# A change to a kernel

A Trainium2 kernel in raw Bass. Each change is traced through the code before it is run; then its result is given, and at the end why.

## The inputs

From the reference program:

~~~python
kernel_name = 'mk_adaln_attn_ffn_d1_seqx_r8_ba4d8b'
~~~

The reference program's inputs, by name, type and shape:

~~~text
x: float32 [8, 128, 512]
itok_B_0_23: int32 [8]
itok_B_4_50: int32 [8]
L0_cond_W: float32 [512, 512]
L0_cond_b: float32 [512]
L0_cond_lora_As: float32 [32, 512, 16]
L0_cond_lora_Bs: float32 [32, 16, 512]
L0_attn_scales_q: float32 [4, 4096]
L0_attn_scales_k: float32 [4, 1024]
L0_attn_scales_v: float32 [4, 1024]
L0_attn_scales_o: float32 [32, 512]
L0_attn_qw_q: int32 [512, 4096]
L0_attn_qw_k: int32 [512, 1024]
L0_attn_qw_v: int32 [512, 1024]
L0_attn_qw_o: int32 [4096, 512]
L0_cond2_A: float32 [64, 512, 16]
L0_cond2_B: float32 [64, 16, 512]
L0_ffn_gamma: float32 [512]
L0_ffn_beta: float32 [512]
L0_ffn_w1: float32 [512, 512]
L0_ffn_b1: float32 [512]
L0_ffn_w3: float32 [512, 512]
L0_ffn_b3: float32 [512]
~~~

## The kernel

This version passes the check below. Parts that the changes do not touch are left out, as marked.

~~~python
import concourse.bass as bass
from concourse import mybir
from contextlib import ExitStack
import numpy as np
F32 = mybir.dt.float32
F32R = mybir.dt.float32r
BF16 = mybir.dt.bfloat16
F16 = mybir.dt.float16
I32 = mybir.dt.int32
ALU = mybir.AluOpType
ACT = mybir.ActivationFunctionType
AX = mybir.AxisListType
P = 128
B = 8
D = 512
T = B * P
C = D // P
NH, NKV = 32, 8
REP = NH // NKV
R = 16
HALF = T // 2
HB = B // 2
ZERO = 8.0
SCALE = float(1.0 / np.sqrt(np.float32(P)))
# ... lines 25 to 27 left out
HALF_MAGIC = MAGIC + 26112.0
QMAX = 127.0
# ... lines 30 to 36 stand in the diff
    inv = (np.float32(1.0) / np.power(np.float32(10000.0), np.arange(0, P, 2, dtype=np.float32) / np.float32(P)))
    ang = (np.arange(P, dtype=np.float32)[None, :] * inv.astype(np.float32)[:, None]).astype(np.float32)
    t[:, K_COS:K_COS + P] = np.concatenate([np.cos(ang), np.cos(ang)], 0)
    t[:, K_SIN:K_SIN + P] = np.concatenate([-np.sin(ang), np.sin(ang)], 0)
    t[:, K_TRI:K_TRI + P] = np.where(np.arange(P)[:, None] >= np.arange(P)[None, :], 0.0, MASKED)
    t[:, K_ONE:K_ONE + P] = 1.0
# ... lines 43 to 48 stand in the diff
    const_dram = nc.inline_tensor(shape_constants(), name="shape_constants").ap()
    ctx = ExitStack()
    with ctx:
        ctx.enter_context(nc.allow_non_contiguous_dma(reason="a bias of 512 values, one per partition"))
        def sb(name, shape, dt=F32):
            return ctx.enter_context(nc.sbuf_tensor(name, shape, dt))
        def sem(name):
            return ctx.enter_context(nc.semaphore(name))
        consts = sb("consts", [P, K_END])
        ident, ones = consts[:, K_ID:K_ID + P], consts[:, K_ONE:K_ONE + P]
        tri = consts[:, K_TRI:K_TRI + P]
        cos, sin = consts[:, K_COS:K_COS + P], consts[:, K_SIN:K_SIN + P]
# ... lines 61 to 66 stand in the diff
        lora_parity = sb("lora_parity", [P, 2])
        accT = sb("accT", [P, C, T])
# ... lines 69 to 76 left out
        wo_i = sb("wo_i", [P, 2, D], I32)
        wo = sb("wo", [P, 2, D], F32R)
        stage = sb("stage", [P, 4, HALF])
        kT = sb("kT", [P, T])
        qT = sb("qT", [P, 2, T])
        v_now = sb("v_now", [P, B, P])
        raw_q = sb("raw_q", [P, 2, HALF])
# ... lines 84 to 87 left out
        rope_c = sb("rope_c", [P, 2, HALF])
        rope_s = sb("rope_s", [P, 2, HALF])
        probs = sb("probs", [P, 2, 2, HALF])
        probsT = sb("probsT", [P, 2, HALF])
        so_cols = sb("so_cols", [P, NH, C])
        so_now = sb("so_now", [P, 2, C])
        sc_cols = sb("sc_cols", [P, NH + 2 * NKV, C])
# ... lines 95 to 99 left out
        ffT = sb("ffT", [P, 2, C, D], BF16)
        ff_scale = sb("ff_scale", [P, 2, C])
        ff_inv = sb("ff_inv", [P, 2, C])
        ff_row = sb("ff_row", [P, 2, D])
        rows = sb("rows", [P, 3, D])
        w_q = sb("w_q", [P, 4, D], BF16)
# ... lines 106 to 115 stand in the diff
        x_nat = eight
# ... lines 117 to 123 stand in the diff
        w_rounded = [w_q[:, k, :] for k in range(4)] + [y_qT[:, m, k, :, :].rearrange("p c n -> p (c n)") for m in range(2) for k in range(2)]
        diag = probsT[:, :, :]
# ... lines 126 to 143 stand in the diff
        pair = [ctx.enter_context(nc.psum_tensor(f"pair{n}", [P, 2, HALF], F32)) for n in range(3)]
        flow = [ctx.enter_context(nc.psum_tensor(f"flow{n}", [P, HALF], F32)) for n in range(2)]
        banks = [pair[n // 2][:, n % 2, :] for n in range(6)] + [flow[0][:, :], flow[1][:, :]]
        d_const, d_la, d_na, d_bias = sem("d_const"), sem("d_la"), sem("d_na"), sem("d_bias")
        d_w = [sem(f"d_w{n}") for n in range(C)]
        d_x = [sem(f"d_x{b}") for b in range(B)]
        d_tables = sem("d_tables")
        d_ids = sem("d_ids")
        d_sc, d_rows = sem("d_sc"), sem("d_rows")
# ... lines 153 to 164 left out
        lowT_done, lowT_kept = sem("lowT_done"), sem("lowT_kept")
# ... lines 166 to 168 left out
        step_done, act_drained, dve_drained = sem("step_done"), sem("act_drained"), sem("dve_drained")
        swapped_q, swapped_k = sem("swapped_q"), sem("swapped_k")
        q_cos, q_sin, q_roped = sem("q_cos"), sem("q_sin"), sem("q_roped")
# ... lines 172 to 176 left out
        exp_done, inv_done, probs_done = sem("exp_done"), sem("inv_done"), sem("probs_done")
        probsT_done, probsT_kept = sem("probsT_done"), sem("probsT_kept")
        pv_done, ctx_kept, ctx_split = sem("pv_done"), sem("ctx_kept"), sem("ctx_split")
# ... lines 180 to 188 stand in the diff
        top_found = [sem("y1_top_found"), sem("y2_top_found")]
        rounded = [sem("y1_rounded"), sem("y2_rounded")]
        yT_done = [sem("y1T_done"), sem("y2T_done")]
        yT_kept = [sem("y1T_kept"), sem("y2T_kept")]
# ... lines 193 to 199 stand in the diff
                  [(Q, 0), (O, 1), (Q, 1), (Q, 2), (Q, 3), (K, 2), (O, 2), (O, 3), (K, 3), (O, 0)],
                  [(Q, 0), (O, 1), (Q, 1), (Q, 2), (Q, 3), (V, 0), (V, 1), (O, 2), (O, 3), (V, 2), (O, 0)],
                  [(Q, 0), (O, 1), (Q, 1), (Q, 2), (Q, 3), (V, 3), (O, 2), (O, 3), (O, 0)]]
        STEPS = [(h, s) for h in range(REP) for s in PERIOD[h]]
        SKIPPED = 3
        def present(h, s, first, last):
            if first and h == 0 and s[0] == O and s[1] > 0:
                return False
            return not (last and (s[0] in (K, V) or s[0] == Q and h >= 2))
        def by_act(s):
            return s[0] != O and s[1] == 0
        def pair_of(h, s, last=False):
# ... lines 212 to 222 left out
        def drains_by(g, h, s, first, last):
            act = by_act(s)
            if h < 0:
                later = [t for t in PERIOD[h][PERIOD[h].index(s) + 1:] if by_act(t) == act]
                return ACT_GROUP * g - len(later) if act else DVE_GROUP * g - (SKIPPED + len(later))
            mine = [t for t in STEPS if present(*t, first, last) and by_act(t[1]) == act]
            done = mine.index((h, s)) + 1
            if first:
                return done
            return ACT_GROUP * g + done if act else DVE_GROUP * g + (done - SKIPPED)
# ... lines 233 to 240 left out
        STEPS_LOOP = steps_by(NKV - 1, REP - 1, (O, 0), False, True)
        DRAINS_LOOP = drains_by(NKV - 1, REP - 1, (O, 0), False, True)
        Q_PAIRS = [pair[2], pair[1], pair[0], pair[2]]
        V_PAIRS = [pair[1], pair[0], pair[2], pair[1]]
# ... lines 245 to 250 stand in the diff
        LOW_ORDER = [2 * q + j for j in range(2) for q in range(HB)]
        def two_seqs(q):
            return slice(2 * q * P, (2 * q + 2) * P)
        SCALED = [banks[0], banks[2], banks[4], banks[6], banks[0], banks[2], banks[0], banks[2]]
        RESID = [banks[3], banks[7]] + [banks[4]] * (B - 2)
        LATE_OUT = 4
        def turned_rows(m, b):
            return banks[3 if m and b < B - 1 else 1][:, 0:C * P // 2].bitcast(F16)
# ... lines 259 to 284 left out
        def flat(ap):
            return ap.rearrange("p f n -> p (f n)")
        def scale_slot(kind, n=0):
            return {K: 2, V: 3}.get(kind, n % 2)
        def seq(b):
            return slice(b * P, (b + 1) * P)
# ... lines 291 to 296 left out
        def _(sp):
# ... lines 298 to 302 left out
            for b in range(B):
# ... lines 304 to 306 left out
                sp.dma_start(lB[lora_place(b), :],
                             lora_b[bass.ds(ia, 1), :, :].rearrange("a r o -> (a r) o")).then_inc(d_la, 16)
            def load_kv(g):
                wait(sp, wk_made, g)
                wait(sp, wv_made, g)
                for j, (w, landed) in enumerate(((qw_k, d_wk), (qw_v, d_wv))):
                    sp.dma_start(wkv_i[:, j, :, :], w[:, bass.ds(g * P, P)].rearrange("(c p) n -> p c n", p=P)).then_inc(landed, 16)
            def load_q(g):
                wait(sp, wq_made, REP * g)
                sp.dma_start(wq_i[:, :, :], qw_q[:, bass.ds(g * REP * P, REP * P)].rearrange("(c p) n -> p c n", p=P)).then_inc(d_wq, 16)
            def load_output(g, h):
                m = REP * g + h
                wait(sp, wo_made, m - 1)
                sp.dma_start(wo_i[:, h % 2, :], qw_o[bass.ds(m * P, P), :]).then_inc(d_wo[h % 2], 16)
            load_kv(0)
# ... lines 322 to 328 stand in the diff
            load_output(0, 0)
            load_output(0, 1)
            def swap_half(kind, u, f, *before):
                into, done = (swap_k, early_swap_k) if kind == K else (swap_q, early_swap_q)
                for w in before:
                    sp.wait_ge(*w)
                sp.wait_ge(early_added, 3 * u + 3)
                for a, b in ((0, P // 2), (P // 2, 0)):
                    sp.dma_start(into[a:a + P // 2, f, :], early_home(kind, f)[b:b + P // 2, :]).then_inc(done, 16)
            def swap(into, source, done):
                for a, b in ((0, P // 2), (P // 2, 0)):
                    sp.dma_start(into[a:a + P // 2, :, :], source[b:b + P // 2, :, :]).then_inc(done, 16)
# ... lines 341 to 382 left out
        def _(pool):
# ... lines 384 to 428 left out
            def body(g, first, last):
                for h in range(REP):
# ... lines 431 to 472 left out
                    if not (first and h == 0):
                        if not (first and h == 1):
                            pool.wait_ge(dve_drained, drains_by(g, h - 1, (O, 3), first, last))
                        pool.tensor_copy(so_now[:, h % 2:h % 2 + 1, :], so_cols[:, bass.ds(n, 1), :]).then_inc(so_set, 1)
# ... lines 477 to 492 left out
                        copy_scale((h + 1) % 2, n + 3, q_scale_set)
# ... lines 494 to 503 stand in the diff
            def add_residual(b):
                pool.wait_ge(ff_scaled[1], b + 1)
                pool.wait_ge(res_kept, b + 1)
                pool.tensor_tensor(y_out[b], probs[:, 0, b % 2, :], resid[b], ALU.add).then_inc(out_made, 1)
# ... lines 508 to 520 left out
        def _(act):
# ... lines 522 to 579 left out
            def early(kind, u, f, n=0):
                act.wait_ge(early_proj, 4 * u + 1)
                act.activation(early_home(kind, f), early_bank(u, 0), ACT.Copy,
                               scale=sc_now[:, scale_slot(kind, n), 0:1]).then_inc(early_first, 1)
            def early_wide(kind, u, into, n=0):
                act.wait_ge(early_proj, 4 * u + 1)
                act.activation(flat(raw(kind)[:, :, :]), flat(into[:, :, :]), ACT.Copy,
                               scale=sc_now[:, scale_slot(kind, n), 0:1]).then_inc(early_first, 1)
            def exps(n, f, bank):
                act.wait_ge(negmax_done, 2 * n + f + 1)
                for b in range(HB):
                    e = act.activation(probs[:, 0, f, seq(b)], bank[:, seq(b)], ACT.Exp,
                                       bias=negmax[:, f, b:b + 1], accum_out=rowsum[:, f, b:b + 1])
# ... lines 593 to 617 left out
            for m in range(2):
                act.wait_ge(ffrow_done, m + 1)
                act.activation(ff_row[:, m, :], banks[2 + m], ACT.Copy).then_inc(ffrow_kept, 1)
# ... lines 621 to 626 left out
            act.wait_ge(early_swap_q, 64)
            early_wide(V, 5, V_PAIRS[0])
# ... lines 629 to 636 stand in the diff
            def body(g, first, last):
                for h in range(REP):
                    n = REP * g + h
                    def drain_first(kind, n):
                        act.wait_ge(step_done, steps_by(g, h, (kind, 0), first, last))
                        act.activation(flat(raw(kind)[:, :, :]), flat(pair[pair_of(h, (kind, 0), last)][:, :, :]), ACT.Copy,
                                       scale=sc_now[:, scale_slot(kind, h), 0:1]).then_inc(act_drained, 1)
                    def keep_turned(f):
                        act.wait_ge(probsT_done, 2 * n + f + 1)
                        act.activation(probsT[:, f, :], flow[f][:, :], ACT.Copy).then_inc(probsT_kept, 1)
                    def keep_values(turned, f):
                        act.wait_ge(vT_done, 2 * turned + f + 1)
                        act.activation(v_now[:, HB * f:HB * f + HB, :], per_seq(flow[f][:, :]), ACT.Copy).then_inc(v_kept, 1)
                    def seed_mask(f):
                        if not seeded(h, last):
                            return
                        act.wait_ge(ctx_split, 2 * n + f + 1)
# ... lines 654 to 697 left out
                        keep_values(g + 1, 0)
                    if not (first and h == 0):
# ... lines 700 to 717 stand in the diff
            def keep_residual(b):
                act.wait_ge(resT_done, b + 1)
                act.activation(resid[b], RESID[b], ACT.Copy).then_inc(res_kept, 1)
            def keep_yT(m, b):
                act.wait_ge(yT_done[m], b + 1)
                act.activation(y_qT[:, m, b % 2, :, :], turned_rows(m, b).rearrange("p (c n) -> p c n", c=C),
                               ACT.Copy, bias=-HALF_ZERO).then_inc(yT_kept[m], 1)
            def round_rows(m, b):
                act.wait_ge(top_found[m], b + 1)
                src = y_g[:, b % 2, :] if m else y_ln[b]
                act.activation(y_tmp[m][:, b % 2, :], src, ACT.Identity, bias=magic,
                               scale=y_inv[:, m, b:b + 1]).then_inc(rounded[m], 1)
# ... lines 730 to 783 left out
        def _(dve):
            own = [0]
            def link(ins):
                own[0] += 1
                ins.then_inc(dve_own, 1)
                dve.wait_ge(dve_own, own[0])
# ... lines 790 to 792 left out
            def find_scale(k):
                m, c = k // C, k % C
                src, scale, inv = w_nat[k], ff_scale[:, m, c:c + 1], ff_inv[:, m, c:c + 1]
# ... lines 796 to 860 left out
            def early_wide(kind, u, pairs, n=0, then=None):
                into = flat(raw(kind)[:, :, :])
                dve.wait_ge(early_first, u + 1)
                for j in range(1, C):
# ... lines 865 to 867 left out
                    dve.scalar_tensor_tensor(out=into, in0=flat(pairs[j][:, :, :]), scalar=sc_now[:, scale_slot(kind, n), j:j + 1],
                                             in1=into, op0=ALU.mult, op1=ALU.add).then_inc(early_added, 1)
                    if then:
                        then(j)
            def maxima(n, f, last_head=False):
                dve.wait_ge(scores_done, 2 * n + f + 1)
                dve.tensor_reduce(negmax[:, f, :], per_seq(score_bank(f, last_head)), AX.X, ALU.max, negate=True).then_inc(negmax_done, 1)
# ... lines 875 to 880 left out
            early_groups(Q, 3, 1)
# ... lines 882 to 887 stand in the diff
                    def inverse(f):
                        dve.wait_ge(exp_done, 2 * n + f + 1)
                        dve.reciprocal(rowinv[:, f, :], rowsum[:, f, :]).then_inc(inv_done, 1)
                    def drain(kind, j):
                        if not present(h, (kind, j), first, last):
                            return
                        dve.wait_ge(step_done, steps_by(g, h, (kind, j), first, last))
                        if j == 1:
                            dve.wait_ge(act_drained, drains_by(g, 0 if kind == K else h, (kind, 0), first, last))
                        else:
                            at = {(K, 2): 0, (K, 3): 1, (V, 2): 2, (V, 3): 2}.get((kind, j), h)
                            dve.wait_ge(dve_drained, drains_by(g, at, (kind, j - 1), first, last))
                        into = flat(raw(kind)[:, :, :])
                        dve.scalar_tensor_tensor(out=into, in0=flat(pair[pair_of(h, (kind, j), last)][:, :, :]),
                                                 scalar=sc_now[:, scale_slot(kind, h), j:j + 1], in1=into,
                                                 op0=ALU.mult, op1=ALU.add).then_inc(dve_drained, 1)
                    def add_output(c):
# ... lines 905 to 909 left out
                        if not (first and (h == 0 or h == 1 and c > 0)):
                            dve.wait_ge(dve_drained, drains_by(g, h - 1, (O, c), first, last))
                        a = accT[:, c, :]
                        dve.scalar_tensor_tensor(out=a, in0=flat(pair[pair_of(h, (O, c), last)][:, :, :]),
                                                 scalar=so_now[:, (h if c == 0 else h - 1) % 2, c:c + 1],
                                                 in1=a, op0=ALU.mult, op1=ALU.add).then_inc(dve_drained, 1)
                    def split_context(f):
                        dve.wait_ge(ctx_kept, 2 * n + f + 1)
                        dve.tensor_tensor(ctx_lo[:, h % 2, half[f]], flow[f][:, :], ctx_hi[:, h % 2, half[f]],
                                          ALU.subtract).then_inc(ctx_split, 1)
# ... lines 920 to 926 left out
                    for j in range(1, C):
# ... lines 928 to 933 stand in the diff
                    if h == 2:
# ... lines 935 to 941 left out
                    if not (last and h == 3):
# ... lines 943 to 950 stand in the diff
                        drain(K, 3)
                    if h == 2:
                        drain(V, 2)
                    add_output(0)
# ... lines 955 to 994 stand in the diff
                    dve.wait_ge(gelu_done, b + 1)
# ... lines 996 to 998 left out
                link(dve.tensor_reduce(top, y_g[:, b % 2, :] if m else y_ln[b], AX.X, ALU.max, apply_absolute_value=True))
                link(dve.tensor_scalar(y_scale[:, m, b:b + 1], top, 1.0 / QMAX, TINY, ALU.mult, ALU.max))
                dve.reciprocal(y_inv[:, m, b:b + 1], y_scale[:, m, b:b + 1]).then_inc(top_found[m], 1)
            def scale_product(m, b):
# ... lines 1003 to 1008 left out
                dve.scalar_tensor_tensor(out=out, in0=layer_bank(m, b), scalar=y_scale[:, m, b:b + 1],
                                         in1=ff_row[:, m, :], op0=ALU.mult, op1=ALU.mult).then_inc(ff_scaled[m], 1)
# ... lines 1011 to 1059 left out
        def _(pe):
# ... lines 1061 to 1064 left out
            def turn_x(b, bank):
                pe.wait_ge(d_x[b], 16)
                for c in range(C):
                    mm = pe.transpose(bank[:, seq(c)], x_nat[b][:, seq(c)], ident)
                mm.then_inc(xT_done, 1)
            def lora_rows():
                for c in range(C):
                    tokens = accT[:, c, :].rearrange("p (j b n) -> p b j n", j=2, b=HB)
                    for q in range(HB):
                        mm = pe.matmul(banks[4][STRIPS[q], 0:2 * P].rearrange("p (j n) -> p j n", j=2), lA[:, c, STRIPS[q]],
# ... lines 1075 to 1077 left out
            for o in range(C):
                turn_x(o, banks[o])
                pe.wait_ge(d_w[o], 16)
                for c in range(C):
                    mm = pe.transpose(banks[4 + o][:, seq(c)], W_nat[o][:, seq(c)], ident)
# ... lines 1083 to 1108 left out
            def linear_lora(f):
                pe.wait_ge(u_kept, 1)
                for s in range(HB):
                    wait(pe, strips_done, C * (HB * f + s))
                    for o in range(C):
                        q = (o + s) % HB
                        mm = pe.matmul(linear_bank(C * f + o)[:, seq(q)], lB[STRIPS[q], seq(o)], uT[STRIPS[q], seq(f)],
# ... lines 1116 to 1148 left out
            def scores(f, par, bank, masked=False):
                if not masked:
                    pe.matmul(bank, ident_b[:, :], on_each_seq(tri_b[:, :]), start=True, stop=False)
                for b in range(HB):
                    t = seq(HB * f + b)
                    mm = pe.matmul(bank[:, seq(b)], qT[:, par, t], kT[:, t], start=False, stop=(b == HB - 1), skip_group_check=masked)
                mm.then_inc(scores_done, 1)
            def turn_values(f, bank):
                for b in range(HB):
                    mm = pe.transpose(bank[:, seq(b)], raw_v[:, f, seq(b)], ident)
                mm.then_inc(vT_done, 1)
            def double_step(into, w, upper, lower):
                for f in range(2):
                    pe.matmul(into[:, f, :], w, upper[:, half[f]], start=True, stop=False)
                    mm = pe.matmul(into[:, f, :], w, lower[:, half[f]], start=False, stop=True)
                mm.then_inc(step_done, 1)
            def early_wide(kind, j, into):
                w = wkv[:, 1, j, :] if kind == V else wq[:, 1, j, :]
                for f in range(2):
                    pe.matmul(into[:, f, :], w, h_hi[:, j, half[f]], start=True, stop=False)
                    mm = pe.matmul(into[:, f, :], w, h_lo[:, j, half[f]], start=False, stop=True)
# ... lines 1170 to 1201 left out
            pe.wait_ge(d_na, 16 * 2 * B)
            for c in range(C):
                mm = pe.transpose(banks[7][:, seq(c)], nB[:, seq(c)], ident)
            mm.then_inc(lowT_done, 1)
            pe.wait_ge(wv_made, 1)
            for j in range(3):
                pe.wait_ge(early_added, 13 + j)
# ... lines 1209 to 1218 stand in the diff
            scores(1, 0, score_bank(1, False))
# ... lines 1220 to 1226 stand in the diff
                    def free_pair(kind, j):
                        before = before_on_pair(h, (kind, j), first, last)
                        if before is not None:
                            drained = act_drained if by_act(before[1]) else dve_drained
                            pe.wait_ge(drained, drains_by(g, *before, first, last))
                        elif pair_of(h, (kind, j), last) == 2:
# ... lines 1233 to 1253 left out
                    def turn_probs(f):
# ... lines 1255 to 1257 left out
                        for b in range(HB):
                            mm = pe.transpose(flow[f][:, seq(b)], probs[:, 0, f, seq(b)], ident)
                        mm.then_inc(probsT_done, 1)
                    def context(f):
# ... lines 1262 to 1264 left out
                        for b in range(HB):
                            mm = pe.matmul(flow[f][:, seq(b)], v_now[:, HB * f + b, :], probsT[:, f, seq(b)],
                                           start=(b == 0), stop=(b == HB - 1), skip_group_check=True)
                        mm.then_inc(pv_done, 1)
                    def values_ahead(f):
                        if h == 3 and not last:
                            if f == 0:
                                pe.wait_ge(dve_drained, drains_by(g, h, (V, 3), first, last))
                            pe.wait_ge(ctx_split, 2 * n + f + 1)
                            turn_values(f, flow[f])
                    def scores_ahead(f):
                        if last and h == 3:
                            return
                        if h == 3:
                            pe.wait_ge(v_kept, 2 * g + 2 + f + 1)
                            pe.wait_ge(k_roped, 2 * g + 2 + f + 1)
                        elif last and h == 2:
                            pe.wait_ge(dve_drained, drains_by(g, 1, (O, 3), first, last))
                        else:
                            pe.wait_ge(mask_seeded, 2 * SEEDED * g + 2 * h + f + 1)
                        pe.wait_ge(q_roped, 2 * n + 2 + f + 1)
                        scores(f, (h + 1) % 2, score_bank(f, last and h == 2), seeded(h, last))
                    project(Q, 0)
                    output(1)
                    project(Q, 1)
                    project(Q, 2)
                    if not last:
# ... lines 1292 to 1298 stand in the diff
                        turn_probs(1)
                        context(0)
# ... lines 1301 to 1308 left out
                        project(V, 0)
                        project(V, 1)
# ... lines 1311 to 1316 stand in the diff
                    if not (last and h >= 2):
                        output(3)
# ... lines 1319 to 1330 left out
                        scores_ahead(1)
            over_groups(pe, body)
# ... lines 1333 to 1351 stand in the diff
            def scaled_pair(p):
                pe.wait_ge(ln_done, 4 * p - 6)
                scaled_product(2 * p)
                scaled_product(2 * p + 1)
# ... lines 1356 to 1366 stand in the diff
                mm.then_inc(resT_done, 1)
            def turn_rows(m, b):
                if m == 0 and b == 0:
                    pe.wait_ge(half_made, 1)
                pe.wait_ge(rounded[m], b + 1)
                if m == 1 and b == B - 1:
                    pe.wait_ge(yT_kept[0], B)
                elif b >= 1:
                    pe.wait_ge(yT_kept[m], b)
                elif m == 1:
                    pe.wait_ge(res_kept, 1)
                for c in range(C):
                    mm = pe.transpose(turned_rows(m, b)[:, seq(c)], rounded_rows(m, b)[:, seq(c)], ident_h[:, :])
                mm.then_inc(yT_done[m], 1)
            def layer(m, b):
# ... lines 1382 to 1390 left out
                for c in range(C):
# ... lines 1392 to 1401 stand in the diff
                pe.matmul(banks[1], ident_b[:, :], ffT[:, 0, 0, :], start=True, stop=True)
# ... lines 1403 to 1459 left out
~~~

## The check

Each version is built for the chip and then run in the instruction-level simulator with its race detector on. The run must end, and the outputs must be finite and agree with the reference within bounds. A version can fail by a data race, a semaphore race, a deadlock, NaN or inf, wrong values, a read of memory that it has not written, or a refusal by the build. The simulator fills memory that was never written with NaN and refuses most reads of bytes that still belong to an earlier tile.

## Change 1, to the kernel above

~~~diff
--- before.py
+++ after.py
@@ -30,7 +30,8 @@
 EPS = 1e-5
 TINY = 1e-8
 K_ID, K_COS, K_SIN, K_TRI, K_ONE, K_BLK = 0, P, 2 * P, 3 * P, 4 * P, 5 * P
-K_MAG, K_PAR, K_END = K_BLK + B, K_BLK + B + 1, K_BLK + B + 3
+K_MAG, K_PAR = K_BLK + B, K_BLK + B + 1
+K_STR, K_END = K_PAR + 2, K_PAR + 6
 def shape_constants():
     t = np.zeros((P, K_END), np.float32)
     t[:, K_ID:K_ID + P] = np.eye(P, dtype=np.float32)
@@ -43,6 +44,7 @@
     t[:, K_BLK:K_BLK + B] = np.arange(P)[:, None] // R == np.arange(B)[None, :]
     t[:, K_MAG] = HALF_MAGIC
     t[:, K_PAR:K_PAR + 2] = np.arange(P)[:, None] // R % 2 == np.arange(2)[None, :]
+    t[:, K_STR:K_STR + 4] = np.arange(P)[:, None] // (2 * R) == np.arange(4)[None, :]
     return t
 def build(nc, x, ids_a, ids_b, W, bias, lora_a, lora_b, sc_q, sc_k, sc_v, sc_o, qw_q, qw_k, qw_v, qw_o,
           low_a, low_b, gamma, beta, w1, b1, w3, b3, out):
@@ -61,6 +63,7 @@
         low_mask = consts[:, K_BLK:K_BLK + B]
         magic = consts[:, K_MAG:K_MAG + 1]
         parity = consts[:, K_PAR:K_PAR + 2]
+        in_strip = consts[:, K_STR:K_STR + 4]
         ident_b = sb("ident_b", [P, P], BF16)
         ident_h = sb("ident_h", [P, P], F16)
         tri_b = sb("tri_b", [P, P], BF16)
@@ -106,10 +109,9 @@
         y_qT = sb("y_qT", [P, 2, 2, C, P], BF16)
         WT = sb("WT", [P, C, D])
         low_bT = sb("low_bT", [P, C, P])
-        low_aT = sb("low_aT", [P, D])
+        low_nat = sb("low_nat", [P, C, P])
+        low_gram = sb("low_gram", [P, P])
         low_gT = sb("low_gT", [P, D])
-        low_sum = sb("low_sum", [P, 2])
-        squares = sb("squares", [P, HB])
         b3_col = sb("b3_col", [P, C])
         v_flat = v_now[:, :, :].rearrange("p b n -> p (b n)")
         eight = [stage[:, b, :] for b in range(4)] + [raw_v[:, 0, :], raw_v[:, 1, :], v_flat[:, 0:D], v_flat[:, D:2 * D]]
@@ -117,7 +119,6 @@
         W_nat = [raw_q[:, 0, :], raw_q[:, 1, :], raw_k[:, 0, :], raw_k[:, 1, :]]
         lA = qT[:, 0, 0:C * P].rearrange("p (c n) -> p c n", c=C)
         lB = qT[:, 0, C * P:C * P + D]
-        nA = qT[:, 1, 0:C * P].rearrange("p (c n) -> p c n", c=C)
         nB = qT[:, 1, C * P:C * P + D]
         uT = raw_v[:, 0, 0:2 * P]
         w_nat = [probs[:, i, j, :] for i in range(2) for j in range(2)] + [swap_q[:, 0, :], swap_q[:, 1, :], swap_k[:, 0, :], swap_k[:, 1, :]]
@@ -126,18 +127,17 @@
         sc_nat = rope_c[:, 0, :]
         so_nat = rope_c[0:NH, 1, :]
         k_turned = probs[:, 1, :, :]
-        low_h = kT[:, 0:2 * P]
+        low_h, low_m = kT[:, 0:2 * P], kT[:, 2 * P:4 * P]
+        tail_o = raw_q[:, :, :].rearrange("p f n -> p (f n)")
         q_flat = qT[:, :, :].rearrange("p a (b i) -> p (a b) i", i=D)
         y_ln = eight
         resid = [q_flat[:, b, :] for b in range(4)] + [WT[:, b, :] for b in range(4)]
         y_tmp, y_h, y_g = (raw_q, raw_k), rope_c, rope_s
         y_out = [t[:, f, :] for t in (probsT, swap_q, swap_k, probs[:, 1, :, :]) for f in range(2)]
         ids = sb("ids", [1, 2, B], I32)
-        stats = sb("stats", [P, B, 6])
-        moments = sb("moments", [P, B, 2])
         var = sb("var", [P, B])
         std = sb("std", [P, B])
-        rstd = sb("rstd", [P, 3, B])
+        rstd = sb("rstd", [P, 2, B])
         y_max = sb("y_max", [P, 2, B])
         y_scale = sb("y_scale", [P, 2, B])
         y_inv = sb("y_inv", [P, 2, B])
@@ -180,9 +180,11 @@
         mask_seeded = sem("mask_seeded")
         blank_made = sem("blank_made")
         so_set, mask_made, table_set = sem("so_set"), sem("mask_made"), sem("table_set")
-        lowh_done, lowh_kept, low_done = sem("lowh_done"), sem("lowh_kept"), sem("low_done")
-        low_summed, low_mean, low_centred, low_scaled = sem("low_summed"), sem("low_mean"), sem("low_centred"), sem("low_scaled")
-        squares_done = sem("squares_done")
+        lowh_done, lowh_kept, low_scaled = sem("lowh_done"), sem("lowh_kept"), sem("low_scaled")
+        low_summed, low_centred, low_turned = sem("low_summed"), sem("low_centred"), sem("low_turned")
+        gram_done, gram_kept = sem("gram_done"), sem("gram_kept")
+        lowm_done, lowm_kept, squares_done = sem("lowm_done"), sem("lowm_kept"), sem("squares_done")
+        tail_kept, tail_added = sem("tail_kept"), sem("tail_added")
         var_done, std_done, ln_done = sem("var_done"), sem("std_done"), sem("ln_done")
         scaled_done, b3_added = sem("scaled_done"), sem("b3_added")
         resT_done, res_kept = sem("resT_done"), sem("res_kept")
@@ -193,7 +195,7 @@
         ff_done = [sem("ff1_done"), sem("ff2_done")]
         ff_scaled = [sem("ff1_scaled"), sem("ff2_scaled")]
         b1_added, gelu_done = sem("b1_added"), sem("gelu_done")
-        stats_done, half_made = sem("stats_done"), sem("half_made")
+        half_made = sem("half_made")
         out_made, out_late = sem("out_made"), sem("out_late")
         Q, K, V, O = "q", "k", "v", "o"
         PERIOD = [[(Q, 0), (O, 1), (Q, 1), (Q, 2), (Q, 3), (K, 0), (O, 2), (O, 3), (K, 1), (O, 0)],
@@ -245,6 +247,8 @@
         TAIL_PAIR = {1: 0, 2: 2, 3: 1}
         STRIP = 2 * R
         STRIPS = [slice(STRIP * q, STRIP * q + STRIP) for q in range(HB)]
+        LOWH_BY = [2 * HB, 3 * HB, HB, 5 * HB]
+        LOWH_ALL = 5 * HB
         def lora_place(b):
             a = STRIP * (b % HB) + R * (b // HB)
             return slice(a, a + R)
@@ -322,7 +326,7 @@
             load_q(0)
             for b in range(B):
                 ib = sp.value_load(ids[0:1, 1, b:b + 1], min_val=0, max_val=low_a.shape[0] - 1)
-                sp.dma_start(nA[:, :, b * R:(b + 1) * R],
+                sp.dma_start(low_nat[:, :, b * R:(b + 1) * R],
                              low_a[bass.ds(ib, 1), :, :].rearrange("a (c p) r -> p (a c) r", p=P)).then_inc(d_na, 16)
                 sp.dma_start(nB[b * R:(b + 1) * R, :],
                              low_b[bass.ds(ib, 1), :, :].rearrange("a r i -> (a r) i")).then_inc(d_na, 16)
@@ -494,10 +498,10 @@
                     if h == 0 and not last:
                         copy_scale(3, NH + NKV + 1 + g, v_scale_set)
             over_groups(pool, body)
-            pool.wait_ge(d_rows, 64)
-            pool.wait_ge(low_centred, 1)
-            pool.tensor_tensor(low_gT[:, :], low_aT[:, :], rows[:, 0, :], ALU.mult).then_inc(low_scaled, 1)
             pool.tensor_copy(ident_h[:, :], ident).then_inc(half_made, 1)
+            pool.wait_ge(tail_kept, 1)
+            pool.wait_ge(lowh_done, LOWH_BY[2])
+            pool.tensor_tensor(accT[:, 2, :], accT[:, 2, :], tail_o, ALU.add).then_inc(tail_added, 1)
             def add_bias(b):
                 pool.wait_ge(ff_scaled[0], b + 1)
                 pool.tensor_tensor(y_h[:, b % 2, :], y_h[:, b % 2, :], rows[:, 2, :], ALU.add).then_inc(b1_added, 1)
@@ -629,8 +633,6 @@
             dequant_q(0, 2)
             act.wait_ge(lowT_done, 1)
             act.activation(low_bT[:, :, :], banks[7].rearrange("p (c n) -> p c n", c=C), ACT.Copy).then_inc(lowT_kept, 1)
-            act.wait_ge(lowT_done, 2)
-            act.activation(low_aT[:, :], banks[6], ACT.Copy).then_inc(lowT_kept, 1)
             for f in range(2):
                 act.wait_ge(vT_done, f + 1)
                 act.activation(v_now[:, HB * f:HB * f + HB, :], per_seq(banks[4 + f]), ACT.Copy).then_inc(v_kept, 1)
@@ -700,18 +702,21 @@
                         seed_mask(0)
                     seed_mask(1)
             over_groups(act, body)
-            act.wait_ge(low_summed, 1)
-            act.activation(low_sum[:, 1:2], low_sum[:, 0:1], ACT.Copy, scale=-1.0 / D).then_inc(low_mean, 1)
-            act.wait_ge(low_mean, 1)
-            act.activation(low_aT[:, :], low_aT[:, :], ACT.Identity, bias=low_sum[:, 1:2]).then_inc(low_centred, 1)
             act.activation(std[:, 0:1], ident[:, 0:1], ACT.Sqrt).then_inc(table_set, 1)
+            def add_b3(c):
+                act.wait_ge(lowh_done, LOWH_BY[c])
+                if c == 2:
+                    act.wait_ge(tail_added, 1)
+                act.activation(accT[:, c, :], accT[:, c, :], ACT.Identity, bias=b3_col[:, c:c + 1]).then_inc(b3_added, 1)
+            act.wait_ge(so_set, NH)
+            act.wait_ge(q_cos, 2 * (NH - 1))
+            act.wait_ge(swapped_q, 32 * (NH - 1))
+            act.wait_ge(step_done, STEPS_LOOP + 2)
+            act.activation(tail_o, flat(pair[TAIL_PAIR[2]][:, :, :]), ACT.Copy, scale=so_now[:, (NH - 1) % 2, 2:3]).then_inc(tail_kept, 1)
             act.wait_ge(d_rows, 64)
-            for c in range(C):
-                act.wait_ge(lowh_done, HB * (c + 1))
-                act.activation(accT[:, c, :], accT[:, c, :], ACT.Identity, bias=b3_col[:, c:c + 1]).then_inc(b3_added, 1)
-            for k in range(HB, B):
-                act.wait_ge(low_done, k + 1)
-                act.activation((rope_c, rope_s)[k % 2][:, k // 2 % 2, :], banks[LOW_ORDER[k]], ACT.Square, accum_out=squares[:, k - HB:k - HB + 1]).then_inc(squares_done, 1)
+            add_b3(1)
+            add_b3(3)
+            add_b3(2)
             act.wait_ge(var_done, 1)
             act.activation(std[:, :], var[:, :], ACT.Sqrt).then_inc(std_done, 1)
             act.activation(y_inv[:, 1, 0:1], ident[:, 0:1], ACT.Gelu).then_inc(table_set, 1)
@@ -882,6 +887,20 @@
             early_wide(Q, 4, Q_PAIRS, n=1, then=lambda j: maxima(0, 0) if j == 1 else None)
             early_wide(V, 5, V_PAIRS)
             maxima(0, 1)
+            def centre_factor():
+                dve.wait_ge(low_summed, 1)
+                dve.scalar_tensor_tensor(out=low_nat[:, :, :], in0=banks[4][:, 0:P].unsqueeze(1).broadcast_to([P, C, P]), scalar=-1.0 / D,
+                                         in1=low_nat[:, :, :], op0=ALU.mult, op1=ALU.add).then_inc(low_centred, 1)
+            def keep_gram():
+                dve.wait_ge(gram_done, 1)
+                dve.scalar_tensor_tensor(out=low_gram[:, :].rearrange("p (q n) -> p q n", q=HB),
+                                         in0=banks[4][:, 0:P].rearrange("p (q n) -> p q n", q=HB), scalar=1.0 / D,
+                                         in1=in_strip.unsqueeze(2).broadcast_to([P, HB, STRIP]),
+                                         op0=ALU.mult, op1=ALU.mult).then_inc(gram_kept, 1)
+            def scale_factor():
+                dve.wait_ge(d_rows, 64)
+                dve.wait_ge(low_turned, 1)
+                dve.tensor_tensor(low_gT[:, :], banks[5], rows[:, 0, :], ALU.mult).then_inc(low_scaled, 1)
             def body(g, first, last):
                 for h in range(REP):
                     n = REP * g + h
@@ -928,6 +947,11 @@
                         drain(Q, j)
                         if first and h == 0 and j == 1:
                             inverse(1)
+                    if last and h == 2:
+                        centre_factor()
+                    if last and h == 3:
+                        keep_gram()
+                        scale_factor()
                     split_context(0)
                     if h == 1:
                         drain(K, 2)
@@ -943,8 +967,6 @@
                         maxima(n + 1, 0, last and h == 2)
                     if last and h == 2:
                         maxima(n + 1, 1, True)
-                    if last and h == 0:
-                        dve.tensor_reduce(low_sum[:, 0:1], low_aT[:, :], AX.X, ALU.add).then_inc(low_summed, 1)
                     if h == 0:
                         drain(K, 1)
                     if h == 1:
@@ -955,40 +977,34 @@
                     if not (last and h >= 2):
                         maxima(n + 1, 1)
             over_groups(dve, body)
-            for i, c in enumerate(range(1, C)):
-                dve.wait_ge(step_done, STEPS_LOOP + i + 1)
+            for c in (1, 3):
+                dve.wait_ge(step_done, STEPS_LOOP + c)
                 dve.wait_ge(dve_drained, drains_by(NKV - 1, REP - 1, (O, c), False, True))
                 a = accT[:, c, :]
                 dve.scalar_tensor_tensor(out=a, in0=flat(pair[TAIL_PAIR[c]][:, :, :]), scalar=so_now[:, (NH - 1) % 2, c:c + 1],
                                          in1=a, op0=ALU.mult, op1=ALU.add).then_inc(dve_drained, 1)
-            dve.wait_ge(lowh_done, HB * C)
+            dve.wait_ge(d_rows, 64)
+            dve.wait_ge(dve_drained, DRAINS_LOOP)
+            dve.wait_ge(lowh_done, LOWH_BY[0])
+            dve.tensor_scalar(accT[:, 0, :], accT[:, 0, :], b3_col[:, 0:1], None, ALU.add).then_inc(b3_added, 1)
+            dve.wait_ge(lowh_done, LOWH_ALL)
             dve.tensor_tensor(low_h.rearrange("p (j n) -> p j n", j=2), flow[0][:, 0:2 * P].rearrange("p (j n) -> p j n", j=2),
                               parity.unsqueeze(2).broadcast_to([P, 2, P]), ALU.mult).then_inc(lowh_kept, 1)
-            evens = [LOW_ORDER[k] for k in range(HB)]
-            for k, b in enumerate(evens):
-                dve.wait_ge(low_done, k + 1)
-                ins = dve.bn_stats(stats[:, b, :], banks[b])
-                ins.then_inc(stats_done, 1)
-            dve.wait_ge(stats_done, HB)
-            for b in evens:
-                ins = dve.bn_aggr(moments[:, b, :], stats[:, b, :])
-                if b == evens[-1]:
-                    link(ins)
-            by_parity = var[:, :].rearrange("p (q j) -> p j q", j=2)
-            dve.tensor_scalar(by_parity[:, 0, :], moments[:, :, 1].rearrange("p (q j) -> p j q", j=2)[:, 0, :], EPS, None, ALU.add)
-            dve.wait_ge(squares_done, HB)
-            link(dve.tensor_scalar(by_parity[:, 1, :], squares[:, :], 1.0 / D, EPS, ALU.mult, ALU.add))
-            dve.tensor_scalar(rstd[:, 2, :], var[:, :], 0.5, None, ALU.mult).then_inc(var_done, 1)
+            dve.wait_ge(lowh_kept, 1)
+            dve.wait_ge(lowm_done, 1)
+            dve.tensor_tensor(low_m, banks[7][:, 0:2 * P], low_h, ALU.mult).then_inc(lowm_kept, 1)
+            dve.wait_ge(squares_done, 2)
+            dve.tensor_scalar(var[:, :], banks[7][:, 2 * P:2 * P + B], 0.0, EPS, ALU.max, ALU.add).then_inc(var_done, 1)
+            dve.wait_ge(var_done, 1)
             dve.wait_ge(std_done, 1)
             link(dve.reciprocal(rstd[:, 0, :], std[:, :]))
             link(dve.tensor_tensor(rstd[:, 1, :], rstd[:, 0, :], rstd[:, 0, :], ALU.mult))
-            link(dve.tensor_tensor(rstd[:, 1, :], rstd[:, 1, :], rstd[:, 2, :], ALU.mult))
-            link(dve.tensor_scalar(rstd[:, 1, :], rstd[:, 1, :], -1.0, 1.5, ALU.mult, ALU.add))
-            link(dve.tensor_tensor(rstd[:, 0, :], rstd[:, 0, :], rstd[:, 1, :], ALU.mult))
+            link(dve.scalar_tensor_tensor(out=rstd[:, 1, :], in0=rstd[:, 1, :], scalar=-0.5, in1=var[:, :], op0=ALU.mult, op1=ALU.mult))
+            link(dve.scalar_tensor_tensor(out=rstd[:, 0, :], in0=rstd[:, 1, :], scalar=1.5, in1=rstd[:, 0, :], op0=ALU.add, op1=ALU.mult))
             dve.wait_ge(d_rows, 64)
             def norm(b):
                 dve.wait_ge(scaled_done, b + 1)
-                dve.scalar_tensor_tensor(out=y_ln[b], in0=SCALED[b], scalar=rstd[:, 0, LOW_ORDER[b]:LOW_ORDER[b] + 1], in1=rows[:, 1, :],
+                dve.scalar_tensor_tensor(out=y_ln[b], in0=SCALED[b], scalar=rstd[:, 0, b:b + 1], in1=rows[:, 1, :],
                                          op0=ALU.mult, op1=ALU.add).then_inc(ln_done, 1)
             def find_top(m, b):
                 if m:
@@ -1209,10 +1225,6 @@
                 early_wide(V, j, V_PAIRS[j])
             pe.wait_ge(early_first, 6)
             early_wide(V, 3, V_PAIRS[3])
-            pe.wait_ge(exp_done, 1)
-            for c in range(C):
-                mm = pe.transpose(banks[6][:, seq(c)], nA[:, c, :], ident)
-            mm.then_inc(lowT_done, 1)
             pe.wait_ge(lowT_kept, 1)
             pe.wait_ge(k_roped, 2)
             pe.wait_ge(q_roped, 2)
@@ -1220,7 +1232,25 @@
             pe.wait_ge(early_added, 18)
             for f in range(2):
                 turn_values(f, banks[4 + f])
-            pe.wait_ge(lowT_kept, 2)
+            def sum_factor():
+                for c in range(C):
+                    mm = pe.matmul(banks[4][:, 0:P], ones, low_nat[:, c, :], start=(c == 0), stop=(c == C - 1))
+                mm.then_inc(low_summed, 1)
+            def gram_factor():
+                pe.wait_ge(exp_done, 2 * NH - 1)
+                pe.wait_ge(low_centred, 1)
+                for c in range(C):
+                    mm = pe.matmul(banks[4][:, 0:P], low_nat[:, c, :], low_nat[:, c, :], start=(c == 0), stop=(c == C - 1))
+                mm.then_inc(gram_done, 1)
+            def turn_factor():
+                pe.wait_ge(exp_done, 2 * NH)
+                for c in range(C):
+                    mm = pe.transpose(banks[5][:, seq(c)], low_nat[:, c, :], ident)
+                mm.then_inc(low_turned, 1)
+            def low_rows(c, tokens, first=False, last=False):
+                for q in range(HB):
+                    pe.matmul(flow[0][STRIPS[q], 0:2 * P], low_bT[:, c, STRIPS[q]], tokens[:, two_seqs(q)],
+                              start=first, stop=last, skip_group_check=True).then_inc(lowh_done, 1)
             def body(g, first, last):
                 for h in range(REP):
                     n = REP * g + h
@@ -1292,7 +1322,14 @@
                         turn_probs(0)
                     project(Q, 3)
                     if last and h >= 2:
+                        if h == 3:
+                            gram_factor()
                         output(2)
+                        if h == 2:
+                            pe.wait_ge(dve_drained, drains_by(g, 1, (O, 3), first, last))
+                            sum_factor()
+                        if h == 3:
+                            turn_factor()
                         output(3)
                     if last:
                         turn_probs(0)
@@ -1311,6 +1348,10 @@
                     if h == 3:
                         project(V, 3)
                     context(1)
+                    if last and h == 3:
+                        pe.wait_ge(ctx_split, 2 * n + 1)
+                        pe.wait_ge(dve_drained, drains_by(g, h, (O, 3), first, last))
+                        low_rows(2, accT[:, 2, :], first=True)
                     if not (last and h >= 2):
                         output(2)
                     values_ahead(0)
@@ -1333,19 +1374,27 @@
             for c in range(1, C):
                 here = [t for t in STEPS if present(*t, False, True) and pair_of(*t, True) == TAIL_PAIR[c]]
                 pe.wait_ge(dve_drained, drains_by(NKV - 1, *[t for t in here if not by_act(t[1])][-1], False, True))
+                if c == 2:
+                    pe.wait_ge(gram_kept, 1)
+                    pe.wait_ge(low_scaled, 1)
                 slot = (NH - 1) % 2
                 double_step(pair[TAIL_PAIR[c]], wo[:, slot, seq(c)], ctx_hi[:, slot, :], ctx_lo[:, slot, :])
-            for c in range(C):
-                pe.wait_ge(dve_drained, DRAINS_LOOP + c)
-                for q in range(HB):
-                    mm = pe.matmul(flow[0][STRIPS[q], 0:2 * P], low_bT[:, c, STRIPS[q]], accT[:, c, two_seqs(q)],
-                                   start=(c == 0), stop=(c == C - 1), skip_group_check=True)
-                    mm.then_inc(lowh_done, 1)
+            pe.wait_ge(dve_drained, DRAINS_LOOP)
+            low_rows(0, accT[:, 0, :])
+            pe.wait_ge(dve_drained, DRAINS_LOOP + 1)
+            low_rows(1, accT[:, 1, :])
+            pe.wait_ge(tail_kept, 1)
+            low_rows(2, tail_o)
+            pe.wait_ge(dve_drained, DRAINS_LOOP + 2)
+            low_rows(3, accT[:, 3, :], last=True)
+            pe.wait_ge(gram_kept, 1)
             pe.wait_ge(lowh_kept, 1)
-            pe.wait_ge(low_centred, 1)
-            for b in LOW_ORDER:
-                pe.matmul(banks[b], low_h[STRIPS[b // 2], seq(b % 2)], low_aT[STRIPS[b // 2], :],
-                          start=True, stop=True).then_inc(low_done, 1)
+            pe.matmul(banks[7][:, 0:2 * P], low_gram[:, :], low_h, start=True, stop=True).then_inc(lowm_done, 1)
+            def sum_squares():
+                pe.wait_ge(lowm_kept, 1)
+                for j in range(2):
+                    pe.matmul(banks[7][:, 2 * P + HB * j:2 * P + HB * (j + 1)], low_m[:, seq(j)], in_strip,
+                              start=True, stop=True).then_inc(squares_done, 1)
             def scaled_product(b):
                 seat = LOW_ORDER[b]
                 pe.matmul(SCALED[b], low_h[STRIPS[seat // 2], seq(seat % 2)], low_gT[STRIPS[seat // 2], :], start=True, stop=True).then_inc(scaled_done, 1)
@@ -1356,11 +1405,11 @@
             def turn_residual(b):
                 if b == 0:
                     pe.wait_ge(b3_added, C)
-                if b < 2:
-                    pe.wait_ge(squares_done, 2 * b + 2)
+                if b == 1:
+                    pe.wait_ge(var_done, 1)
                 elif b == 2:
                     pe.wait_ge(ln_done, 3)
-                else:
+                elif b > 2:
                     pe.wait_ge(res_kept, b)
                 for c in range(C):
                     mm = pe.transpose(RESID[b][:, seq(c)], accT[:, c, seq(LOW_ORDER[b])], ident)
@@ -1392,10 +1441,11 @@
                     mm = pe.matmul(layer_bank(m, b), y_qT[:, m, b % 2, c, :], ffT[:, m, c, :],
                                    start=(c == 0), stop=(c == C - 1))
                 mm.then_inc(ff_done[m], 1)
-            pe.wait_ge(low_scaled, 1)
-            for b in range(HB):
-                pe.wait_ge(stats_done, b + 1)
-                scaled_product(b)
+            scaled_product(0)
+            scaled_product(1)
+            sum_squares()
+            scaled_product(2)
+            scaled_product(3)
             turn_residual(0)
             turn_residual(1)
             for _ in range(8):
~~~

### Trace

1. The diff in order.
 - Constants: K_STR adds 4 columns, K_END becomes K_PAR+6; `in_strip` marks 32-row strips.
 - SBUF: `low_aT`, `low_sum`, `squares`, `stats`, `moments` leave. `low_nat [P,C,P]` and `low_gram [P,P]` arrive, `nA` (an alias of qT) goes, `low_m` and `tail_o` alias kT and raw_q, and rstd has 2 rows.
 - Semaphores: `low_done`, `low_mean`, `stats_done` go; `low_turned`, `gram_*`, `lowm_*`, `tail_*` come.
 - LOWH_BY = [8, 12, 4, 20], LOWH_ALL = 20.
 - SP: the factor DMA goes to `low_nat`.
 - Pool: adds `tail_o` into accT chunk 2.
 - ACT: the second lowT keep goes; it scales tail chunk 2 and adds b3 to chunks 1, 3, 2.
 - DVE: `centre_factor` in the last group at h=2, `keep_gram` and `scale_factor` at h=3; tail chunks 1 and 3; b3 for chunk 0; variance from a Gram product.
 - PE: `sum_factor` (h=2, banks[4]), `gram_factor` (h=3, banks[4]), `turn_factor` (h=3, banks[5]), split `low_rows`, the lowm product and `sum_squares` in banks[7], and new residual waits.

2. Does the new algebra hold? `ones` times `low_nat` gives each column's sum over D, and -1/D of it is added to every chunk, so the factor is centred. The Gram matrix is masked to its 32-row blocks and scaled by 1/D. `low_m` is (Gram × low_h) × low_h, and multiplying its columns by `in_strip` sums each strip per token. Column HB*j+q is sequence 2q+j, which is LOW_ORDER[4j+q], so `rstd[:, 0, b:b + 1]` is the matching column. The Newton step is (1.5 - 0.5·var·r²)·r. The algebra closes.

3. Do the `low_rows` counts fit? The PE order is chunk 2 (4), chunk 0 (8), chunk 1 (12), tail_o (16), chunk 3 (20). LOWH_BY[2]=4, [0]=8, [1]=12, [3]=20 agree. Each strip has its own start=True, and the Trainium skill's PSUM page gives the zero region as bank × written quadrants, so the four strips do not clear one another. flow[0] is free after `pe.wait_ge(ctx_split, 2 * n + 1)`; `values_ahead` and `scores_ahead` do nothing at the last head. This closes.

4. Is the tail consistent? The steps are c=1, 2, 3, giving STEPS_LOOP+1, +2, +3. ACT waits +2 for pair[2], DVE waits +1 and +3. Drains reach DRAINS_LOOP+1 and +2, which PE waits before chunks 1 and 3. `tail_o` is read by PE after `tail_kept`; Pool waits tail_kept and lowh_done 4, and ACT waits tail_added before chunk 2's bias. raw_q reuse waits q_cos 62 and swapped_q 992, whose incrementers are left out. `so_set, NH` also depends on an unprinted increment for head 0. Nothing printed contradicts these counts.

5. Are the end banks ordered? banks[7]: lowm, then the DVE read, then `sum_squares` after lowm_kept, then the var read, then RESID[1] after var_done. banks[0], [2], [4], [6] for the scaled products follow drains +1, +2, tail_kept and lowh_kept. Four b3 additions meet `b3_added, C`. low_gT is ordered by `pe.wait_ge(low_scaled, 1)` at c=2. This closes.

6. Is a new operand illegal? The broadcast of banks[4] is the only PSUM tensor input of its DVE instruction, its other tensor being SBUF; `keep_gram` and `scale_factor` are alike. Pool's addition reads SBUF only. The first reader of `low_nat` follows `pe.wait_ge(d_na, 16 * 2 * B)`. SBUF growth is 2576 bytes against about 2312 removed, and the total cannot be formed. Any unseen wait for lowT_done 2 cannot be judged from the printed lines.

7. Last group, h=3. `gram_factor` waits exp_done 63 before writing banks[4]; `turn_factor` waits exp_done 64 before banks[5]. These waits are only needed if head 31's scores sit in banks[4] and [5], though the definition of `score_bank` is left out. DVE reads the Gram matrix after gram_done and the turned factor after low_turned; the tail's c=2 waits gram_kept and low_scaled before reusing pair[2]. No cycle shows: the exponentials of head 31 rest on scores from h=2. This closes.

8. Last group, h=2, banks[4]. PE waits the (O,3) drain of h=1 and writes the sum. DVE then runs `dve.wait_ge(low_summed, 1)` and reads banks[4] in `centre_factor`. Later in PE's order `scores(f, ..., score_bank(f, True))` for head 31 writes the same bank, if step 7's inference is right. What holds that write until the DVE read ends? The printed branch is
 `elif last and h == 2: pe.wait_ge(dve_drained, drains_by(g, 1, (O, 3), first, last))`
 followed by `pe.wait_ge(q_roped, 2 * n + 2 + f + 1)`. The first was met before `sum_factor` was issued. The second concerns head 31's queries, projected at h=1, since `present` drops Q at h>=2. Neither names low_centred; the only printed PE wait on it is in `gram_factor`, at h=3.

9. Could another PE wait imply it? `output(3)` follows `sum_factor`, but its pair's earlier drain is probably `add_output(1)`, ahead of the centring on DVE. DVE's next printed act after centring is `split_context(0)`; the ordinary branch would reach it through mask_seeded, but the last h=2 branch skips that. `output(0)` may wait a later DVE drain, yet DVE runs both head-31 maxima before `add_output(0)`, which suggests that the scores precede it. The placement of `scores_ahead(0)` and the waits inside `turn_probs` and `context` are left out, so a transitive order is not excluded; no printed line supplies one.

10. What would the overlap be? It is a PE write to a bank that DVE may still be reading, with PE and DVE on separate streams. The Trainium skill's PSUM page counts such same-bank, same-quadrant access as a collision with wrong data. Program order on PE places the sum before the scores, but says nothing about the DVE read between them.

11. Weighing. The tail, the Gram product and the variance close on their own waits. The weakest place is banks[4] at last h=2, between `centre_factor`'s read and head 31's first score write: `scores_ahead` shows no wait on low_centred. The fault depends on unprinted placement, so it is likely rather than certain. The forecast is a data race there, with a pass nearly as likely if an unprinted wait already follows the centring.

Verdict before the run: it fails with a data race (chance of passing: 46 in 100).

### Result

The version failed with a data race.

~~~text
PsumBankConflict: PSUM bank conflict (core 0): PE WRITE(pair2) and the earlier DVE READ(pair2) both use PSUM bank 4, partitions 0-31, and nothing orders them: the earlier instruction is DVE instruction #517 and engine PE is only synchronized with DVE instructions through #514.
Prior Instruction I-2550 : DVE TensorScalarPtr wait:S[low_summed]>=1 out=[dt.float32@low_nat_set:[[512, 128], [1, 512]]] in=[dt.float32@pair2_set:[[1024, 128], [0, 4], [1, 128]], -0.001953125, dt.float32@low_nat_set:[[512, 128], [1, 512]]] op0=AluOpType.mult reverse0=False op1=AluOpType.add reverse1=False apply_transpose=False is_tensor_scalar_addr=False is_scalar_tensor_tensor=True is_tensor_tensor_scan=False negate_second_output=False  update:S[low_centred]++1
Current Instruction I-4179 :  PE Matmult wait:S[q_roped]>=63 out=[dt.float32@pair2_set:[[1024, 128], [1, 512]]] in=[dt.bfloat16@tri_b_set:[[128, 128], [0, 4], [1, 128]], dt.bfloat16@ident_b_set:[[128, 128], [1, 128]]] start_tensor_calc=True stop_tensor_calc=False tile_size=(128, 128) tile_position=(0, 0) 
~~~

## Trying a fix

Step 8 found it: DVE #517, I-2550, reads pair2 bank 4 in `centre_factor`; PE I-4179 is the mask matmul of `scores_ahead(0)`, whose `q_roped` 63 wait leaves DVE ordered only through #514. The score branch must wait for `low_centred`, after `sum_factor`.

~~~diff
--- before.py
+++ after.py
@@ -1311,4 +1311,5 @@
                         elif last and h == 2:
                             pe.wait_ge(dve_drained, drains_by(g, 1, (O, 3), first, last))
+                            pe.wait_ge(low_centred, 1)
                         else:
                             pe.wait_ge(mask_seeded, 2 * SEEDED * g + 2 * h + f + 1)
~~~

The wait orders the first score write after DVE's read of bank 4. It should not deadlock: `sum_factor` precedes it on PE, and `centre_factor` precedes head 31's maxima on DVE. No count or buffer changes. The remaining risk is a second fault hidden by this one, in the head 31 Gram banks, the unprinted `so_set` count or the tail, whose printed waits otherwise close. A pass is likely. Chance of passing: 82 in 100.

The patched version passed the check.

The pass confirms that ordering head 31's first score write after DVE's read is enough for the check; it was not run on a chip. This cures the fault and gives up only the racy overlap. The retained `drains_by(g, 1, (O, 3), first, last)` wait is redundant, being met before `sum_factor`. The forecast's open point, `so_set`, raised no failure. No other printed place needs the same wait.

## Why change 1 failed

The rule is the message's: two engines used one PSUM bank and the same partitions with nothing ordering them. The Trainium skill's PSUM page likewise asks for a semaphore between a TensorE write and a VectorE read of one bank and quadrant. Before the change there was no `centre_factor` read there, so the drain wait sufficed.

On a chip, not run, an overlap would raise `PSUM_COLLISION` and spoil the column sums; the skill page states that harm for overlapping accesses.

The trace in hindsight. Step 8 decided it, and the message confirms its bank, reader and writer. Step 10 gave the matching rule. One figure is false: step 6 counts about 2312 bytes removed, but `low_aT` 2048, `low_sum` 8, `squares` 16, `stats` 192, `moments` 64 and one row of `rstd` 32 make 2360 bytes a partition; the verdict does not rest on it. The result settles the inference of steps 7 and 8 that head 31's scores use `banks[4]`, and step 9's doubt: no unprinted wait orders the pair. Steps 7 to 9 rested on the left-out `score_bank` and the unprinted placement of `scores_ahead(0)`; step 4 left the incrementers of `q_cos`, `swapped_q` and `so_set` open, and step 6 left the space total and a wait for `lowT_done` 2 open. The patched version passing means that none of these failed the check.

To carry over. When a change inserts a new producer and reader into a PSUM bank between an old user and the next matmul, check that the next writer is ordered after the new reader too, by its own wait or through a chain of other waits, and not only after the user its wait was written for.
